# A change to a kernel

A Trainium2 kernel in raw Bass. Each change is traced through the code before it is run; then its result is given, and at the end why.

## The inputs

From the reference program:

~~~python
kernel_name = 'mk_xattn_seq_d2_seqx_r8_d05f78'
~~~

The reference program's inputs, by name, type and shape:

~~~text
x: float32 [16, 256, 160]
ctx_2048: float32 [16, 64, 256]
fside_S_0: float32 [256]
L0_xattn_W_q: float32 [160, 160]
L0_xattn_W_k: float32 [256, 160]
L0_xattn_W_v: float32 [256, 160]
L0_xattn_W_k_ip: float32 [256, 160]
L0_xattn_W_v_ip: float32 [256, 160]
L0_xattn_W_out: float32 [160, 160]
L0_xattn_b_out: float32 [160]
L1_xattn_Wq: float32 [160, 160]
L1_xattn_Wk: float32 [160, 256]
L1_xattn_Wv: float32 [160, 256]
L1_xattn_Wk_ip: float32 [160, 256]
L1_xattn_Wv_ip: float32 [160, 256]
L1_xattn_Wo: float32 [160, 160]
L1_xattn_bo: float32 [160]
~~~

## The kernel

This version passes the check below. Parts that the changes do not touch are left out, as marked.

~~~python
from contextlib import ExitStack
import numpy as np
import concourse.bass as bass
from concourse import mybir
F32 = mybir.dt.float32
BF16 = mybir.dt.bfloat16
ALU = mybir.AluOpType
ACT = mybir.ActivationFunctionType
AX_X = mybir.AxisListType.X
B, S, C, E, T = 16, 256, 160, 256, 64
H, D = 20, 8
N_IP = 4
PAIRS, R = H // 2, 2 * D
HC = C // 2
HP = PAIRS // 2
ROWS = B * S
NT = (T - N_IP, T)
M2 = (2 * NT[0], 2 * NT[1])
SCALE = float(D) ** -0.5
EPS2 = 1e-24
SEM_SCALE = 0.5
Q_PARTS = (0, 0, 0, 1, 1, 2)
K_PARTS = (0, 1, 2, 0, 1, 0)
KR = 16 * len(Q_PARTS)
KM = KR + 4
V_COLS, NUM0, SUM0, QUAD0, VW_COLS = 16, 16, 24, 26, 32
KE = 2
IP_ROW = 32
Z1 = IP_ROW + H * N_IP
STEPS_UNROLLED = 4
N_G = 2 * B
C_ID, C_KHH, C_MV0, C_MV1, C_MHH0, C_MHH1, C_QSEL, C_MVH, C_ONE, C_END = np.cumsum(
    [0, 128, 2, 16, 16, 2, 2, VW_COLS, 2 * H, 128]).tolist()
def constants():
# ... lines 35 to 38 left out
    for layer, (mv, mhh) in enumerate(((C_MV0, C_MHH0), (C_MV1, C_MHH1))):
        for row in range(M2[layer]):
            hh = row // NT[layer]
# ... lines 42 to 45 left out
    for half in range(2):
# ... lines 47 to 50 left out
    for layer in range(2):
        for part in range(2):
# ... lines 53 to 56 left out
class At:
    def __init__(self, base, i=None):
        self.base, self.i = base, i
    def n(self, mul=1, add=0):
        v = self.base * mul + add
        return v if self.i is None else self.i * (STEPS_UNROLLED * mul) + v
    def block(self, mul=1, add=0):
        v = self.base // 2 * mul + add
        return v if self.i is None else self.i * (STEPS_UNROLLED // 2 * mul) + v
    def plus(self, k):
        return At(self.base + k, self.i)
    @property
    def layer(self):
        return self.base // B
def need(eng, sem, n):
    if not isinstance(n, int) or n > 0:
# ... lines 73 to 109 stand in the diff
        def sem(name):
            return stack.enter_context(nc.semaphore(name))
        cst = sb("cst", [128, C_END])
        id16 = sb("id16", [128, 128], BF16)
        wq = [sb(f"wq{n}", [HC, 2, C]) for n in range(2)]
        wk = [sb(f"wk{n}", [128, KE, C]) for n in range(2)]
        wkip, wvip = sb("wkip", [128, KE, C]), sb("wvip", [128, KE, C])
# ... lines 117 to 124 left out
        ca = sb("ca", [128, KE, B * T])
        kt = [sb(f"kt{n}", [HC, 2, B, T]) for n in range(2)]
        vipt = sb("vipt", [HC, 2, B, N_IP])
        ipsq = sb("ipsq", [128, KE, B * N_IP])
        inv = sb("inv", [128, 4, B * N_IP])
        simw = sb("simw", [M2[0], B, 2, N_IP])
        qp = sb("qp", [HC, 3, 2, 2 * S], BF16)
        qr = sb("qr", [HC, 2 * S])
        kmk = sb("kmk", [HC, 2, 2, 128])
        kp = sb("kp", [HC, 3, 2, 2, 128], BF16)
        krem = sb("krem", [HC, 2, 2, 128])
        qs = sb("qs", [128, 2, PAIRS, 2 * S], BF16)
# ... lines 137 to 143 stand in the diff
        vb = [sb(f"vb{n}", [M2[n], 2, PAIRS, VW_COLS]) for n in range(2)]
        sim8 = sb("sim8", [M2[0], 2, N_IP])
        gram = sb("gram", [M2[0], 2, M2[0]])
        cw = sb("cw", [128, 2, KE, M2[0] + T + C])
        cw1 = sb("cw1", [128, 2, KE, M2[1]])
        vpb = sb("vpb", [HC, 2, 2, Z1])
        wz = sb("wz", [Z1, 2, C])
# ... lines 151 to 170 stand in the diff
            sem(n) for n in ("sc_ps", "red_done", "m_hi", "m_lo", "mt_ps", "mt_sb"))
        st_ps, exp_done, u_ps, w_done, core_done = (sem(n) for n in ("st_ps", "exp_done", "u_ps", "w_done", "core_done"))
        vk_ps, v_made, sim_made, gram_made, simv_made = (
            sem(n) for n in ("vk_ps", "v_made", "sim_made", "gram_made", "simv_made"))
        vpb_made, vw_ps, wz_made = sem("vpb_made"), sem("vw_ps"), sem("wz_made")
        ot_sb, ot_ps, r_made, stat_made, z_made = (sem(n) for n in ("ot_sb", "ot_ps", "r_made", "stat_made", "z_made"))
        ip_least, ip_q2, ip_half, ip_rsq, ip_fused, ip_max, ip_less, ip_exp, ip_sum, ip_rec, ip_z = (
            sem(n) for n in ("ip_least", "ip_q2", "ip_half", "ip_rsq", "ip_fused", "ip_max", "ip_less", "ip_exp", "ip_sum",
                             "ip_rec", "ip_z"))
        pool_chain, act_chain = sem("pool_chain"), sem("act_chain")
        zt_ps, zt_sb, y_ps, y_sb, out_done = (sem(n) for n in ("zt_ps", "zt_sb", "y_ps", "y_sb", "out_done"))
        ident = cst[:, C_ID:C_ID + 128]
        def stats(lo, hi):
            return stat[:, :, :, lo:hi].rearrange("p t a c -> p (t a) c")
        def by_head(ap):
# ... lines 186 to 191 stand in the diff
                return z_made, a.n(2, k + 1)
            if what == "sc":
                return red_done, a.n(6, 6 if k == 4 else k + 1)
            if what == "vk":
# ... lines 196 to 220 stand in the diff
                    if t in LOOPS:
                        if before_loop:
                            before_loop(t)
                        with eng.Fori(0, LOOPS[t]) as i:
                            for u in range(STEPS_UNROLLED):
                                body(At(t + u, i))
# ... lines 227 to 253 stand in the diff
            sp.dma_start(wo0[:, :], WO0).then_inc(rest_in, 16)
# ... lines 255 to 261 stand in the diff
                n = a.base % 2
                dst, src, first = ((cw[:, n, :, 0:M2[0] + T], ctx0, 0) if a.layer == 0
                                   else (cw1[:, n, :, :], ctx1, B))
                batch = fixed(sp, a.n(1, -first))
                need(sp, vk_ps, a.n(1, -1))
                sp.dma_start(dst, src[bass.ds(batch, 1)].rearrange("o p k t -> (o p) k t")).then_inc(cw_in[n], 16)
            def store(a, _):
                c = fixed(sp, a.n(S, -ROWS))
                sp.wait_ge(y_sb, a.n(1, 1))
                sp.dma_start(outT[:, :, bass.ds(c, S)], x[:, :, bass.ds(c, S)]).then_inc(out_done, 16)
            def stack_keys(a, _):
# ... lines 273 to 294 stand in the diff
        @block.tensor
        def _(pe):
            def accumulate(out, pairs_, sem_=None, **kw):
                for n, (l, r) in enumerate(pairs_):
# ... lines 299 to 325 stand in the diff
                    if a.base == 0:
                        pe.wait_ge(w_in, 32)
                        pe.wait_ge(x_in[0], 16)
                    elif a.base == 2:
                        pe.wait_ge(x_in[1], 16)
                    elif a.base == 4:
                        pe.wait_ge(x_in[2], 16)
                else:
                    pe.wait_ge(y_sb, a.block(2, 2 - B))
                bank = claim_bank(pe, "q", a, 0)
                rows = bass.ds(a.block(2 * S, -lay * ROWS), 2 * S)
                accumulate(ps[0:HC, bank, :], [(wq[lay][:, h, half * HC:(half + 1) * HC], x[:, h, rows])
                                               for h in range(2)], q_ps)
# ... lines 339 to 347 stand in the diff
                    c = b2 * S + tile * 128
                    last = nc.tensor.matmul(ps[:, bank, n * 128:(n + 1) * 128], qs[0:KR, slot, pair, c:c + 128],
                                            ks[a.layer][0:KR, slot, pair, b2, :], start=True, stop=True)
                last.then_inc(sc_ps, 1)
            def mt_(a, _):
                pe.wait_ge(m_lo, a.n(1, 1))
# ... lines 354 to 365 stand in the diff
                    pe.wait_ge(setup_sb, 12)
                need(pe, exp_done, a.n(5, c - 1))
                for n in range(2):
                    pair = 2 * c + n
                    last = nc.tensor.matmul(ps[0:m, 2 + (a.base + c) % 2, n * S:(n + 1) * S],
                                            ks[a.layer][0:KM, slot, pair, b2, 0:m],
                                            qs[0:KM, slot, pair, b2 * S:(b2 + 1) * S], start=True, stop=True)
                last.then_inc(st_ps, 1)
# ... lines 374 to 386 left out
            def pv(a, grp):
                if grp == 0:
                    need(pe, ot_sb, a.n(1, 0))
                    if a.base == 0:
                        pe.wait_ge(setup_sb, 12)
                    pe.wait_ge(v_made if a.layer else simv_made, a.n(1, 1))
# ... lines 393 to 396 left out
                for pair in group(grp):
                    last = nc.tensor.matmul(out_of(pair), vb[a.layer][:, a.base % 2, pair, :],
# ... lines 399 to 402 left out
            def quad(a, grp):
                pe.wait_ge(w_done, a.n(5, (2, 4, 5)[grp]))
                for pair in group(grp):
                    last = nc.tensor.matmul(out_of(pair), cst[0:M2[0], C_QSEL:C_QSEL + VW_COLS],
# ... lines 407 to 409 left out
            def vk(a, _):
                n = a.base % 2
                pe.wait_ge(cw_in[n], a.block(16, 16))
                if a.base in (0, B):
                    pe.wait_ge(rest_in, 16 * 12)
                bank = claim_bank(pe, "vk", a, 0)
# ... lines 416 to 421 left out
            def vw(a, _):
                pe.wait_ge(vpb_made, a.n(1, 1))
                bank = claim_bank(pe, "vw", a, 0)
                accumulate(ps[0:Z1, bank, 0:C], [(vpb[:, a.base % 2, h, :], wop[:, h, :]) for h in range(2)], vw_ps)
            def ot(a, tile):
                pe.wait_ge(ot_sb, a.n(1, 1))
                bank = claim_bank(pe, "ot", a, tile)
                for grp in range(3):
                    p = 32 * len(group(grp))
                    last = nc.tensor.transpose(ps[:, bank, grp * 128:grp * 128 + p],
                                               ots[0:p, grp, tile * 128:(tile + 1) * 128], cst[0:p, C_ID:C_ID + p])
                last.then_inc(ot_ps, 1)
            def zt_(a, _):
                if a.layer == 0:
                    pe.wait_ge(ip_z, a.n(1, 1))
                pe.wait_ge(z_made, a.n(2, 2))
                bank = claim_bank(pe, "zt", a, 0)
# ... lines 439 to 445 stand in the diff
                if a.layer == 0:
                    pe.wait_ge(wz_made, a.n(1, 1))
                bank = claim_bank(pe, "y", a, 0)
                for mh in range(2):
                    cols = slice(mh * HC, (mh + 1) * HC)
                    if a.layer == 0:
                        ops = [(wo0[:, cols], zt[:, 0, :]), (wz[:, a.base % 2, cols], zt[0:Z1, 1, :])]
                    else:
# ... lines 454 to 488 stand in the diff
                nc.scalar.copy(ots[:, 0:2, :].rearrange("p a b -> p (a b)"), ps[:, 6, :])
                nc.scalar.copy(ots[0:64, 2, :], ps[0:64, 7, 0:S]).then_inc(ot_sb, 1)
# ... lines 491 to 504 stand in the diff
                nc.scalar.copy(kp[:, 1, :, :, :].rearrange("p a b c -> p (a b c)"), krem[:, :, :, :].rearrange("p a b c -> p (a b c)")).then_inc(k_m, 1)
            def exp(a, c):
                m = M2[a.layer]
                act.wait_ge(st_ps, a.n(5, c + 1))
                if c == 0:
                    need(act, core_done, a.n(1, -1))
                nc.scalar.activation(pt[0:m, a.base % 2, 2 * c:2 * c + 2, :].rearrange("p a b -> p (a b)"),
                                     ps[0:m, 2 + (a.base + c) % 2, :], ACT.Exp, scale=SCALE).then_inc(exp_done, 1)
            def rsq(a, _):
                act.wait_ge(ip_q2, a.n(1, 1))
                nc.scalar.activation(e40[:, 2, :], e40[:, 1, :], ACT.Ln).then_inc(act_chain, 1)
                act.wait_ge(act_chain, a.n(1, 2))
                nc.scalar.activation(e40[:, 3, :], e40[:, 2, :], ACT.Exp, scale=-0.5).then_inc(ip_rsq, 1)
            def ipe(a, _):
                act.wait_ge(ip_less, a.n(1, 1))
# ... lines 520 to 527 stand in the diff
                bank = bank_of("zt", a, 0)
                if a.layer == 0:
                    nc.scalar.copy(zt[:, 0, :], ps[:, bank, 0:S])
                    nc.scalar.copy(zt[0:Z1, 1, :], ps[0:Z1, bank, S:2 * S]).then_inc(zt_sb, 1)
# ... lines 532 to 544 stand in the diff
            last.then_inc(sq_made, 1)
            dve.wait_ge(w_in, 32)
            dve.wait_ge(zeroed, 3)
            for n, col in ((0, C_MHH0), (1, C_MHH1)):
                for ring in range(2):
                    nc.vector.tensor_copy(vb[n][:, ring, :, SUM0:SUM0 + 2],
                                          cst[0:M2[n], col:col + 2].unsqueeze(1).broadcast_to([M2[n], PAIRS, 2])).then_inc(vsum, 1)
            def qr_(a, _):
                half = a.base % 2
# ... lines 554 to 557 left out
            def w(a, c):
# ... lines 559 to 562 left out
                nc.vector.tensor_tensor(wt[:, r, 2 * c:2 * c + 2, :].rearrange("p a b -> p (a b)"),
                                        ps[0:M2[0], 4 + (a.base + c) % 2, :],
                                        pt[0:M2[0], r, 2 * c:2 * c + 2, :].rearrange("p a b -> p (a b)"),
                                        ALU.mult).then_inc(w_done, 1)
            def on(a, tile):
                dve.wait_ge(ot_ps, a.n(2, tile + 1))
                o = ps[:, bank_of("ot", a, tile), 0:PAIRS * VW_COLS].rearrange("p (a c) -> p a c", c=VW_COLS)
                if tile == 0:
                    need(dve, z_made, a.n(2, 0))
                nc.vector.reciprocal(rs[:, tile, :, :], o[:, :, SUM0:SUM0 + 2]).then_inc(r_made, 1)
# ... lines 573 to 581 stand in the diff
            def red(a, f):
                nt = NT[a.layer]
                dve.wait_ge(sc_ps, a.n(5, f + 1))
                if f == 0:
                    need(dve, m_lo, a.n(1, 0))
# ... lines 587 to 594 left out
            def neg(a, _):
# ... lines 596 to 598 left out
                nc.vector.tensor_scalar(mc[:, :, 0, :, :], src, -1.0, None, ALU.mult).then_inc(m_hi, 1)
                dve.wait_ge(m_hi, a.n(1, 1))
                for tile in range(2):
                    last = nc.vector.scalar_tensor_tensor(mc[:, tile, 1, :, :], src[:, tile], -1.0, mc[:, tile, 0, :, :],
                                                          ALU.mult, ALU.subtract)
                last.then_inc(m_lo, 1)
            def ipa(a, _):
                dve.wait_ge(stat_made, a.n(2, 2))
                need(dve, ip_fused, a.n(1, 0))
                nc.vector.scalar_tensor_tensor(by_head(e40[:, 0, :]), stats(8, 10), EPS2, stats(8, 10),
                                               ALU.mult, ALU.mult).then_inc(ip_least, 1)
# ... lines 610 to 614 left out
            def ipm(a, _):
                dve.wait_ge(ip_fused, a.n(1, 1))
                nc.vector.tensor_reduce(e40[:, 7, :], e160[:, 0, :, :], AX_X, ALU.max).then_inc(ip_max, 1)
            def ipr(a, _):
# ... lines 619 to 622 left out
            def vprep(a, _):
# ... lines 624 to 636 left out
                nc.vector.tensor_tensor(sim8[:, :, :], o[:, NT[0]:T].unsqueeze(1).broadcast_to([m, 2, N_IP]),
                                        simw[:, bass.ds(a.n(), 1), :, :].rearrange("p o h n -> p (o h) n"),
                                        ALU.mult).then_inc(sim_made, 1)
                nc.vector.tensor_tensor(gram[:, r, :].rearrange("p (h t) -> p h t", h=2),
                                        o[:, 0:NT[0]].unsqueeze(1).broadcast_to([m, 2, NT[0]]),
                                        cst[0:m, C_MHH0:C_MHH0 + 2].unsqueeze(2).broadcast_to([m, 2, NT[0]]),
                                        ALU.mult).then_inc(gram_made, 1)
# ... lines 644 to 647 left out
            def wz_(a, _):
                dve.wait_ge(vw_ps, a.n(1, 1))
                need(dve, y_ps, a.n(1, -1))
                nc.vector.tensor_tensor(wz[:, a.base % 2, :], ps[0:Z1, bank_of("vw", a, 0), 0:C], wrem[:, :],
                                        ALU.add).then_inc(wz_made, 1)
            def ysb(a, _):
                dve.wait_ge(y_ps, a.n(1, 1))
                bank = bank_of("y", a, 0)
                rows = bass.ds(a.n(S, -a.layer * ROWS), S)
                for mh in range(2):
                    last = nc.vector.scalar_tensor_tensor(x[:, mh, rows], ps[0:HC, bank, mh * S:(mh + 1) * S],
                                                          bo[:, a.layer, mh:mh + 1], x[:, mh, rows], ALU.add, ALU.add)
                last.then_inc(y_sb, 1)
            run(DVE_STEP, {"qr": qr_, "w": w, "on": on, "red": red, "neg": neg, "ipa": ipa, "ipm": ipm, "ipr": ipr, "vprep": vprep,
                           "wz": wz_, "ysb": ysb})(dve)
# ... lines 663 to 689 stand in the diff
                need(pool, k_l, a.block(1, 0))
                bs = bass.ds(a.n(1, -lay * B), 2)
                mask = cst[0:HC, C_KHH:C_KHH + 2].unsqueeze(1).unsqueeze(3)
                for half in range(2):
                    out = kmk[:, half, :, :]
                    last = tt(out[:, :, 0:2 * nt].rearrange("p b (h t) -> p b h t", h=2),
                              kt[lay][:, half, bs, 0:nt].unsqueeze(2).broadcast_to([HC, 2, 2, nt]),
                              mask.broadcast_to([HC, 2, 2, nt]), ALU.mult)
                    if lay == 0:
                        last = tt(out[:, :, 2 * nt:].rearrange("p b (h t) -> p b h t", h=2),
                                  kt[0][:, half, bs, nt:T].unsqueeze(2).broadcast_to([HC, 2, 2, N_IP]),
                                  mask.broadcast_to([HC, 2, 2, N_IP]), ALU.mult)
                last.then_inc(k_mask, 1)
            def flat(ap):
                return ap.rearrange("p a b c -> p (a b c)")
            def kr(a, _):
                pool.wait_ge(k_h, a.block(1, 1))
                tt(flat(krem[:, :, :, :]), flat(kmk[:, :, :, :]), flat(kp[:, 0, :, :, :]), ALU.subtract).then_inc(k_r, 1)
            def kl(a, _):
                pool.wait_ge(k_m, a.block(1, 1))
                tt(flat(kp[:, 2, :, :, :]), flat(krem[:, :, :, :]), flat(kp[:, 1, :, :, :]), ALU.subtract).then_inc(k_l, 1)
            def ql(a, _):
                half = a.base % 2
                pool.wait_ge(q_m, a.n(1, 1))
                tt(qp[:, 2, half, :], qr[:, :], qp[:, 1, half, :], ALU.subtract).then_inc(q_l, 1)
            def linked(a, per, k, ins):
                ins.then_inc(pool_chain, 1)
                pool.wait_ge(pool_chain, a.n(per, k))
            IPC = 7
            def ipb(a, _):
# ... lines 720 to 723 left out
                ins = tt(r2, r, r, ALU.mult)
# ... lines 725 to 733 left out
                tt(e160[:, 0, :, :], e160[:, 0, :, :], e160[:, 1, :, :], ALU.add).then_inc(ip_fused, 1)
            def ipd(a, _):
                pool.wait_ge(ip_max, a.n(1, 1))
                tt(e160[:, 1, :, :], e160[:, 0, :, :], e40[:, 7, :].unsqueeze(2).broadcast_to([128, 2 * H, N_IP]),
                   ALU.subtract).then_inc(ip_less, 1)
            def ipz(a, _):
                pool.wait_ge(ip_rec, a.n(1, 1))
                if a.base == 0:
# ... lines 742 to 750 stand in the diff
                    else:
                        linked(a, IPC, 7, ins)
            def vpb_(a, _):
                if a.base == 0:
                    pool.wait_ge(zeroed, 3)
                need(pool, vw_ps, a.n(1, -1))
                for half in range(2):
                    last = tt(vpb[:, a.base % 2, half, IP_ROW:].rearrange("p (h n) -> p h n", n=N_IP),
                              vipt[:, half, bass.ds(a.n(), 1), :].broadcast_to([HC, H, N_IP]),
                              cst[0:HC, C_MVH + half * H:C_MVH + (half + 1) * H].unsqueeze(2).broadcast_to([HC, H, N_IP]),
# ... lines 761 to 767 stand in the diff
    import concourse.bacc as bacc
    from concourse.bass_utils import run_bass_kernel_spmd
# ... lines 770 to 776 stand in the diff
    text = ctx[..., :NT[0]]
    wo = np.asarray(L0_xattn_W_out)
    wrem = np.zeros((Z1, C), np.float32)
    wrem[:C - 128] = wo[128:]
    consts, ones_rows, ident16 = constants()
# ... lines 782 to 787 left out
        "WQ": np.stack([tiles(wq0, HC), tiles(wq1, HC)]),
        "WK": np.stack([tiles(wk0, 128), tiles(wk1, 128)]),
        "WKIP": tiles(np.asarray(L0_xattn_W_k_ip)[:, perm], 128),
        "WV": np.stack([tiles(L0_xattn_W_v, 128), tiles(np.asarray(L1_xattn_Wv).T, 128)]),
        "WVIP": tiles(L0_xattn_W_v_ip, 128),
# ... lines 793 to 811 left out
~~~

## The check

Each version is built for the chip and then run in the instruction-level simulator with its race detector on. The run must end, and the outputs must be finite and agree with the reference within bounds. A version can fail by a data race, a semaphore race, a deadlock, NaN or inf, wrong values, a read of memory that it has not written, or a refusal by the build. The simulator fills memory that was never written with NaN and refuses most reads of bytes that still belong to an earlier tile. The race detector takes semaphore waits and drains, with what follows from them, as order. Queue order serves between TensorE's matmuls and transposes, except in the row-tile case below; on another engine it does not order a compute instruction's write after an earlier compute instruction's read, whatever the distance. It also counts as data races, when nothing orders them, two engines on one PSUM bank and 32-partition quadrant, reads included; two matmuls from different row tiles of one tiling mode into one bank and quadrant; and two Pool instructions in which different Q7 cores both read or both write the same 16 partitions, the cores being counted from each operand's start partition. A wait on an engine's compute instruction covers its earlier compute instructions. Most reads of SBUF or PSUM bytes last written under another tensor's name are refused, padding included.

## Change 1, to the kernel above

~~~diff
--- before.py
+++ after.py
@@ -73,37 +73,65 @@
         eng.wait_ge(sem, n)
 def fixed(eng, v):
     return v if isinstance(v, int) else eng.snap(v)
-PE_STEP = [("st", 0, 0), ("st", 0, 1), ("q", 3, 0), ("u", 0, 0), ("ot", -1, 0), ("st", 0, 2), ("ot", -1, 1),
-           ("u", 0, 1), ("pv", 0, 0), ("sc", 1, 0), ("sc", 1, 1), ("st", 0, 3), ("u", 0, 2), ("quad", 0, 0),
-           ("sc", 1, 2), ("sc", 1, 3), ("st", 0, 4), ("u", 0, 3), ("pv", 0, 1), ("sc", 1, 4), ("vk", 1, 0),
-           ("u", 0, 4), ("quad", 0, 1), ("pv", 0, 2), ("mt", 1, 0), ("zt", -1, 0), ("vw", 0, 0),
-           ("quad", 0, 2), ("y", -1, 0)]
-ACT_STEP = [("otev", -1, 0), ("exp", 0, 0), ("qh", 3, 0), ("exp", 0, 1), ("kh", 3, 0), ("qm", 3, 0), ("exp", 0, 2),
-            ("rsq", -1, 0), ("exp", 0, 3), ("exp", 0, 4), ("ipe", -1, 0), ("km", 3, 0), ("mtev", 1, 0),
-            ("ztev", -1, 0)]
-DVE_STEP = [("qr", 3, 0), ("w", 0, 0), ("on", -1, 0), ("on", -1, 1), ("ipa", -1, 0), ("w", 0, 1), ("red", 1, 0),
-            ("red", 1, 1), ("w", 0, 2), ("red", 1, 2), ("ipm", -1, 0), ("red", 1, 3), ("w", 0, 3), ("red", 1, 4), ("neg", 1, 0), ("ipr", -1, 0),
-            ("vprep", 1, 0), ("w", 0, 4), ("wz", 0, 0), ("ysb", -1, 0)]
-POOL_STEP = [("kmask", 3, 0), ("ql", 3, 0), ("ipb", -1, 0), ("kr", 3, 0), ("ipd", -1, 0), ("vpb", 0, 0),
-             ("ipz", -1, 0), ("kl", 3, 0)]
-SP_STEP = [("cwd", 2, 0), ("kd", 2, 0), ("mtd", 1, 0), ("qd", 3, 0), ("outd", -1, 0)]
+PE_STEP = [
+    [("st", 0, 0), ("st", 0, 1), ("y", -2, 0), ("u", 0, 0), ("st", 0, 2), ("q", 3, 0), ("setup", 3, 0), ("u", 0, 1),
+     ("sc", 1, 0), ("st", 0, 3), ("sc", 1, 1), ("u", 0, 2), ("pv", 0, 0), ("sc", 1, 2), ("st", 0, 4), ("quad", 0, 0),
+     ("sc", 1, 3), ("u", 0, 3), ("sc", 1, 4), ("ot", -1, 0), ("u", 0, 4), ("pv", 0, 1), ("ot", -1, 1), ("keys1", 1, 0),
+     ("vk", 1, 0), ("vw", -1, 0), ("mt", 1, 0), ("quad", 0, 1), ("zt", -1, 0), ("pv", 0, 2), ("quad", 0, 2)],
+    [("st", 0, 0), ("st", 0, 1), ("sc", 1, 0), ("sc", 1, 1), ("ot", -1, 0), ("ot", -1, 1), ("st", 0, 2), ("sc", 1, 2),
+     ("sc", 1, 3), ("st", 0, 3), ("vk", 1, 0), ("q", 3, 0), ("st", 0, 4), ("sc", 1, 4), ("pv", 0, 0), ("mt", 1, 0),
+     ("y", -2, 0), ("vw", -1, 0), ("pv", 0, 1), ("zt", -1, 0), ("pv", 0, 2)]]
+ACT_STEP = [
+    [("exp", 0, 0), ("exp", 0, 1), ("qh", 3, 0), ("kh", 3, 0), ("exp", 0, 2), ("qm", 3, 0), ("exp", 0, 3), ("km", 3, 0),
+     ("setup", 3, 0), ("iplen", 2, 0), ("exp", 0, 4), ("rsq", -1, 0), ("keys1", 1, 0), ("ipe", -1, 0), ("mtev", 1, 0),
+     ("ztev", -1, 0), ("otev", 0, 0)],
+    [("exp", 0, 0), ("exp", 0, 1), ("rsq", -1, 0), ("ipe", -1, 0), ("exp", 0, 2), ("kh", 3, 0), ("exp", 0, 3), ("qh", 3, 0),
+     ("exp", 0, 4), ("qm", 3, 0), ("km", 3, 0), ("mtev", 1, 0), ("ztev", -1, 0), ("otev", 0, 0)]]
+DVE_STEP = [
+    [("ysb", -2, 0), ("w", 0, 0), ("qr", 3, 0), ("w", 0, 1), ("red", 1, 0), ("red", 1, 1), ("w", 0, 2), ("red", 1, 2),
+     ("red", 1, 3), ("w", 0, 3), ("red", 1, 4), ("neg", 1, 0), ("on", -1, 0), ("w", 0, 4), ("on", -1, 1), ("vprep", 1, 0),
+     ("ipa", -1, 0), ("wz", -1, 0), ("ipm", -1, 0), ("ipr", -1, 0)],
+    [("red", 1, 0), ("red", 1, 1), ("on", -1, 0), ("on", -1, 1), ("ipa", -1, 0), ("red", 1, 2), ("red", 1, 3),
+     ("ipm", -1, 0), ("vprep", 1, 0), ("qr", 3, 0), ("red", 1, 4), ("neg", 1, 0), ("ipr", -1, 0), ("ysb", -2, 0), ("wz", -1, 0)]]
+POOL_STEP = [
+    [("ql", 3, 0), ("kr", 3, 0), ("kl", 3, 0), ("iplen", 2, 0), ("vpb", -1, 0), ("ipb", -1, 0), ("ipd", -1, 0),
+     ("ipz", -1, 0), ("kmask", 4, 0)],
+    [("ipb", -1, 0), ("ipd", -1, 0), ("kr", 3, 0), ("vpb", -1, 0), ("ipz", -1, 0), ("ql", 3, 0), ("kl", 3, 0), ("kmask", 4, 0)]]
+SP_STEP = [[("cwd", 2, 0), ("qd", 3, 0), ("kd", 3, 0), ("mtd", 1, 0), ("outd", -2, 0)],
+           [("cwd", 2, 0), ("outd", -2, 0), ("mtd", 1, 0), ("qd", 3, 0), ("kd", 3, 0)]]
 FILLS = ("q", "ot", "sc", "vk", "mt", "zt", "vw", "y")
+SHARED_BANKS = ((0, 1), (0, 1, 4, 5))
 LAYER0_ONLY = ("u", "quad", "vw", "w", "wz", "rsq", "ipe", "ipr", "ipa", "ipb", "ipm", "ipd", "vpb", "ipz")
 LAYER1_ONLY = ("outd",)
 BY_BLOCK = ("kh", "km", "kmask", "kr", "kl", "kd")
-FIRST_STEP, LAST_STEP = -3, N_G
-LOOPS = {1: 3, B + 1: 3}
+ONCE = ("setup", "iplen", "keys1")
+FIRST_STEP, LAST_STEP = -4, N_G + 1
+LOOPS = {3: 2, B + 2: 2}
 def present(what, g):
-    if not 0 <= g < N_G or (what in BY_BLOCK and g % 2):
+    if not 0 <= g < N_G or (what in BY_BLOCK and g % 2) or (what == "qd" and g % 2 == 0) or (what in ONCE and g):
         return False
     return not ((what in LAYER0_ONLY and g >= B) or (what in LAYER1_ONLY and g < B))
-def fill_order():
-    return [(w, t + d, k) for t in range(FIRST_STEP, LAST_STEP + 1) for w, d, k in PE_STEP
-            if w in FILLS and present(w, t + d)]
+def stages_of(steps, t):
+    return [(w, d, k) for w, d, k in steps[t >= B] if present(w, t + d)]
+def bank_users():
+    order, plan, last, turn = [], {}, {}, 0
+    for t in range(FIRST_STEP, LAST_STEP + 1):
+        banks = SHARED_BANKS[t >= B]
+        for w, d, k in stages_of(PE_STEP, t):
+            if w in FILLS:
+                bank, turn = banks[turn % len(banks)], turn + 1
+            elif w == "u":
+                bank = 4 + (t + d + k) % 2
+            else:
+                continue
+            f = (w, t + d, k)
+            order.append((t, f))
+            plan[f] = bank, last.get(bank)
+            last[bank] = f
+    return order, plan
 def xattn_kernel(nc, xT, ctxT, ctx0, ctx1, side, WQ, WK, WKIP, WV, WVIP, WO0, WREM, WOP, WO1, BO,
                  consts, ones_rows, ident16, outT):
-    order = fill_order()
-    number = {f: n for n, f in enumerate(order)}
+    order, plan = bank_users()
     with ExitStack() as stack:
         def sb(name, shape, dt=F32):
             return stack.enter_context(nc.sbuf_tensor(name, shape, dt))
@@ -137,7 +165,7 @@
         ks = [sb(f"ks{n}", [128, 2, PAIRS, 2, 128], BF16) for n in range(2)]
         mx = sb("mx", [128, 2, PAIRS, 2])
         mc = sb("mc", [128, 2, 2, 2, PAIRS], BF16)
-        mt = sb("mt", [8 * PAIRS, 2, 128], BF16)
+        mt = sb("mt", [4 * PAIRS, 2, S], BF16)
         ipraw = sb("ipraw", [128, 4, 2, PAIRS, 2 * N_IP])
         pt = sb("pt", [128, 2, PAIRS, S])
         wt = sb("wt", [M2[0], 2, PAIRS, S])
@@ -151,20 +179,20 @@
         ots = sb("ots", [128, 3, S])
         rs = sb("rs", [128, 2, PAIRS, 2])
         stat = sb("stat", [128, 2, PAIRS, 12])
-        z = sb("z", [128, 2, C + H * N_IP])
+        z = sb("z", [128, 2, 2, C + H * N_IP])
         zt = sb("zt", [128, 2, S])
         e40 = sb("e40", [128, 8, 2 * H])
         e160 = sb("e160", [128, 3, 2 * H, N_IP])
         ps = stack.enter_context(nc.psum_tensor("ps", [128, 8, 512], F32))
-        w_in, c_in, k_in, rest_in = sem("w_in"), sem("c_in"), sem("k_in"), sem("rest_in")
+        w_in, rest_in = sem("w_in"), sem("rest_in")
+        c_in, kv_in = [sem(f"c_in{n}") for n in range(2)], [sem(f"kv_in{n}") for n in range(2)]
         x_in = [sem(f"x_in{n}") for n in range(3)]
         rows_in = sem("rows_in")
         zeroed, vsum, sq_made = sem("zeroed"), sem("vsum"), sem("sq_made")
         setup_ps, setup_sb, inv_step, simw_made = sem("setup_ps"), sem("setup_sb"), sem("inv_step"), sem("simw_made")
         q_ps, q_h, q_r, q_m, q_l = (sem(f"q_{n}") for n in ("ps", "h", "r", "m", "l"))
         k_mask, k_h, k_r, k_m, k_l = (sem(f"k_{n}") for n in ("mask", "h", "r", "m", "l"))
-        q_stacked = [sem(f"q_stacked{n}") for n in range(2)]
-        k_stacked = sem("k_stacked")
+        q_stacked, k_stacked = sem("q_stacked"), sem("k_stacked")
         m_stacked = [sem(f"m_stacked{n}") for n in range(2)]
         cw_in = [sem(f"cw_in{n}") for n in range(2)]
         sc_ps, red_done, m_hi, m_lo, mt_ps, mt_sb = (
@@ -186,6 +214,8 @@
             return ap.rearrange("p (a h) -> p a h", h=2)
         def consumed(f, a):
             what, k = f[0], f[2]
+            if what == "u":
+                return w_done, a.n(5, k + 1)
             if what == "q":
                 return q_r, a.n(1, 1)
             if what == "ot":
@@ -196,25 +226,21 @@
                 return (gram_made if a.layer == 0 else v_made), a.n(1, 1)
             return {"mt": mt_sb, "zt": zt_sb, "vw": wz_made, "y": y_sb}[what], a.n(1, 1)
         def bank_of(what, a, k):
-            return number[what, a.base, k] % 2
+            return plan[what, a.base, k][0]
         def claim_bank(pe, what, a, k):
-            base = a.base
             if a.i is None:
-                n = number[what, base, k]
-                if n >= 2:
-                    f = order[n - 2]
-                    pe.wait_ge(*consumed(f, At(f[1])))
-                return n % 2
-            n = number[what, base + STEPS_UNROLLED, k]
-            f = order[n - 2]
-            pe.wait_ge(*consumed(f, At(f[1] - STEPS_UNROLLED, a.i)))
-            assert number[what, base, k] % 2 == n % 2
-            return n % 2
-        def run(step_list, stages, before_loop=None, after_step=None):
+                bank, before = plan[what, a.base, k]
+                if before:
+                    pe.wait_ge(*consumed(before, At(before[1])))
+                return bank
+            bank, before = plan[what, a.base + STEPS_UNROLLED, k]
+            pe.wait_ge(*consumed(before, At(before[1] - STEPS_UNROLLED, a.i)))
+            assert bank == plan[what, a.base, k][0]
+            return bank
+        def run(steps, stages, before_loop=None):
             def body(t):
-                for what, d, k in step_list:
-                    if present(what, t.base + d):
-                        stages[what](t.plus(d), k)
+                for what, d, k in stages_of(steps, t.base):
+                    stages[what](t.plus(d), k)
             def program(eng):
                 t = FIRST_STEP
                 while t <= LAST_STEP:
@@ -227,27 +253,25 @@
                         t += STEPS_UNROLLED * LOOPS[t]
                     else:
                         body(At(t))
-                        if after_step and t in after_step:
-                            after_step[t]()
                         t += 1
             return program
         block = stack.enter_context(nc.Block())
         @block.sync
         def _(sp):
+            sp.dma_start(x[:, :, 0:2 * S], xT[:, :, 0:2 * S]).then_inc(x_in[0], 16)
+            sp.dma_start(wq[0][:, :, :], WQ[0]).then_inc(w_in, 16)
             sp.dma_start(cst[:, :], consts).then_inc(w_in, 16)
-            sp.dma_start(wq[0][:, :, :], WQ[0]).then_inc(w_in, 16)
-            sp.dma_start(x[:, :, 0:2 * S], xT[:, :, 0:2 * S]).then_inc(x_in[0], 16)
-            sp.dma_start(wkip[:, :, :], WKIP).then_inc(k_in, 16)
-            sp.dma_start(id16[:, :], ident16).then_inc(rest_in, 16)
+            sp.dma_start(wvip[:, :, :], WVIP).then_inc(kv_in[1], 16)
             for n in range(2):
                 for slot in range(2):
                     for b2 in range(2):
                         sp.dma_start(ks[n][KR:KM, slot, :, b2, :],
                                      ones_rows[n].unsqueeze(1).broadcast_to([4, PAIRS, 128])).then_inc(rows_in, 16)
-            sp.dma_start(x[:, :, 2 * S:4 * S], xT[:, :, 2 * S:4 * S]).then_inc(x_in[1], 16)
             for n in range(2):
                 sp.dma_start(cw[:, n, :, M2[0] + T:], WV[0]).then_inc(rest_in, 16)
-            sp.dma_start(wvip[:, :, :], WVIP).then_inc(k_in, 16)
+            sp.dma_start(id16[:, :], ident16).then_inc(rest_in, 16)
+            sp.dma_start(x[:, :, 2 * S:4 * S], xT[:, :, 2 * S:4 * S]).then_inc(x_in[1], 16)
+            sp.dma_start(wk[1][:, :, :], WK[1]).then_inc(rest_in, 16)
             sp.dma_start(wop[:, :, :], WOP).then_inc(rest_in, 16)
             sp.dma_start(wrem[:, :], WREM).then_inc(rest_in, 16)
             sp.dma_start(fside[:, :], side).then_inc(rest_in, 16)
@@ -255,7 +279,6 @@
             sp.dma_start(bo[:, :, :], BO).then_inc(rest_in, 16)
             sp.dma_start(wq[1][:, :, :], WQ[1]).then_inc(rest_in, 16)
             sp.dma_start(wo1[:, :, :], WO1).then_inc(rest_in, 16)
-            sp.dma_start(wk[1][:, :, :], WK[1]).then_inc(rest_in, 16)
             sp.dma_start(wv1[:, :, :], WV[1]).then_inc(rest_in, 16)
             sp.dma_start(x[:, :, 4 * S:], xT[:, :, 4 * S:]).then_inc(x_in[2], 16)
             def load_context(a, _):
@@ -273,22 +296,16 @@
                 sp.wait_ge(k_l, a.block(1, 1))
                 slot = a.base // 2 % 2
                 for j, part in enumerate(K_PARTS):
-                    for half in range(2):
-                        sp.dma_start(ks[a.layer][16 * j:16 * j + 16, slot, half * HP:(half + 1) * HP, :, :],
-                                     kp[:, part, half, :, :]).then_inc(k_stacked, 16)
+                    sp.dma_start(ks[a.layer][16 * j:16 * j + 16, slot, :, :, :], kp[:, part]).then_inc(k_stacked, 16)
             def stack_queries(a, _):
-                half, slot = a.base % 2, a.base // 2 % 2
                 sp.wait_ge(q_l, a.n(1, 1))
+                slot = a.base // 2 % 2
                 for j, part in enumerate(Q_PARTS):
-                    sp.dma_start(qs[16 * j:16 * j + 16, slot, half * HP:(half + 1) * HP, :],
-                                 qp[:, part, half, :]).then_inc(q_stacked[half], 16)
+                    sp.dma_start(qs[16 * j:16 * j + 16, slot, :, :], qp[:, part]).then_inc(q_stacked, 16)
             def stack_maxima(a, _):
                 sp.wait_ge(mt_sb, a.n(1, 1))
                 slot, b2 = a.base // 2 % 2, a.base % 2
-                for tile in range(2):
-                    c = b2 * S + tile * 128
-                    sp.dma_start(qs[KR:KM, slot, :, c:c + 128],
-                                 mt[4 * PAIRS * tile:4 * PAIRS * (tile + 1), b2, :]).then_inc(m_stacked[b2], 16)
+                sp.dma_start(qs[KR:KM, slot, :, b2 * S:(b2 + 1) * S], mt[:, b2, :]).then_inc(m_stacked[b2], 16)
             run(SP_STEP, {"cwd": load_context, "outd": store, "kd": stack_keys, "qd": stack_queries,
                           "mtd": stack_maxima})(sp)
             sp.wait_ge(out_done, 16 * B)
@@ -299,27 +316,34 @@
                     last = nc.tensor.matmul(out, l, r, start=(n == 0), stop=(n == len(pairs_) - 1), **kw)
                 if sem_ is not None:
                     last.then_inc(sem_, 1)
-            def project_keys(layer):
+            def project_keys(layer, n):
                 for half in range(2):
-                    for n in range(2):
-                        accumulate(ps[0:HC, 2 + 2 * half + n, :],
-                                   [(wk[layer][:, e, half * HC:(half + 1) * HC], ca[:, e, n * 512:(n + 1) * 512])
-                                    for e in range(KE)], setup_ps)
-            pe.wait_ge(c_in, 32)
-            project_keys(0)
+                    accumulate(ps[0:HC, 2 + 2 * half + n, :],
+                               [(wk[layer][:, e, half * HC:(half + 1) * HC], ca[:, e, n * 512:(n + 1) * 512])
+                                for e in range(KE)], setup_ps)
             ipc = ca[:, :, :].rearrange("p k (b t) -> p k b t", t=T)[:, :, :, T - N_IP:]
-            pe.wait_ge(k_in, 32)
-            for w, bank in ((wkip, 6), (wvip, 7)):
+            def project_prompts(w, bank):
                 for half in range(2):
                     accumulate(ps[0:HC, bank, half * 64:(half + 1) * 64],
                                [(w[:, e, half * HC:(half + 1) * HC], ipc[:, e]) for e in range(KE)], setup_ps)
-            pe.wait_ge(w_in, 32)
-            pe.wait_ge(sq_made, 1)
-            accumulate(ps[0:128, 7, 128:192], [(cst[:, C_ONE:C_ONE + 128], ipsq[:, e, :]) for e in range(KE)], setup_ps)
-            def late_setup():
+            pe.wait_ge(c_in[0], 32)
+            project_keys(0, 0)
+            pe.wait_ge(c_in[1], 16)
+            pe.wait_ge(kv_in[0], 16)
+            project_prompts(wkip, 6)
+            def setup(a, _):
+                project_keys(0, 1)
+                pe.wait_ge(kv_in[1], 16)
+                project_prompts(wvip, 7)
+                pe.wait_ge(w_in, 32)
+                pe.wait_ge(sq_made, 1)
+                accumulate(ps[0:128, 7, 128:192], [(cst[:, C_ONE:C_ONE + 128], ipsq[:, e, :]) for e in range(KE)],
+                           setup_ps)
+            def keys1(a, _):
                 pe.wait_ge(setup_sb, 8)
                 pe.wait_ge(rest_in, 16 * 12)
-                project_keys(1)
+                for n in range(2):
+                    project_keys(1, n)
             def q(a, _):
                 half, lay = a.base % 2, a.layer
                 if lay == 0:
@@ -339,9 +363,8 @@
             def sc(a, f):
                 slot, b2 = a.base // 2 % 2, a.base % 2
                 if f == 0:
-                    for half in range(2):
-                        pe.wait_ge(q_stacked[half], a.block(16 * len(Q_PARTS), 16 * len(Q_PARTS)))
-                    pe.wait_ge(k_stacked, a.block(32 * len(K_PARTS), 32 * len(K_PARTS)))
+                    pe.wait_ge(q_stacked, a.block(16 * len(Q_PARTS), 16 * len(Q_PARTS)))
+                    pe.wait_ge(k_stacked, a.block(16 * len(K_PARTS), 16 * len(K_PARTS)))
                 bank = claim_bank(pe, "sc", a, f)
                 units = [(f // 2, 4 * (f % 2) + n) for n in range(4)] if f < 4 else [(n // 2, 8 + n % 2) for n in range(4)]
                 for n, (tile, pair) in enumerate(units):
@@ -354,12 +377,14 @@
                 if a.base == 0:
                     pe.wait_ge(rest_in, 16 * 12)
                 bank = claim_bank(pe, "mt", a, 0)
-                nc.tensor.transpose(ps[0:8 * PAIRS, bank, 0:64].bitcast(BF16),
-                                    mc[:, :, :, :, :].rearrange("p t a b c -> p (t a b c)"), id16[:, :]).then_inc(mt_ps, 1)
+                for tile in range(2):
+                    last = nc.tensor.transpose(ps[0:4 * PAIRS, bank, tile * 64:(tile + 1) * 64].bitcast(BF16),
+                                               mc[:, tile].rearrange("p a b c -> p (a b c)"), id16[:, :])
+                last.then_inc(mt_ps, 1)
             def st(a, c):
                 slot, b2, m = a.base // 2 % 2, a.base % 2, M2[a.layer]
                 if c == 0:
-                    pe.wait_ge(m_stacked[b2], a.block(32, 32))
+                    pe.wait_ge(m_stacked[b2], a.block(16, 16))
                     if a.base in (0, B):
                         pe.wait_ge(rows_in, 16 * 8)
                 if a.base == 0 and c == 0:
@@ -439,7 +464,7 @@
                 for tile in range(2):
                     for h, (lo, hi) in enumerate(((0, 128), (128, C + H * N_IP)) if a.layer == 0 else ((0, HC), (HC, C))):
                         last = nc.tensor.transpose(ps[0:hi - lo, bank, h * S + tile * 128:h * S + (tile + 1) * 128],
-                                                   z[:, tile, lo:hi], ident)
+                                                   z[:, a.base % 2, tile, lo:hi], ident)
                 last.then_inc(zt_ps, 1)
             def y(a, _):
                 pe.wait_ge(zt_sb, a.n(1, 1))
@@ -454,35 +479,44 @@
                         ops = [(wo1[:, h, cols], zt[0:HC, h, :]) for h in range(2)]
                     accumulate(ps[0:HC, bank, mh * S:(mh + 1) * S], ops, y_ps if mh else None)
             def settle(t):
-                n = number[[(w, t + d, k) for w, d, k in PE_STEP if w in FILLS and present(w, t + d)][0]]
-                for f in order[n - 2:n]:
-                    pe.wait_ge(*consumed(f, At(f[1])))
+                last = {plan[f][0]: f for step, f in order if step < t}
+                for bank in SHARED_BANKS[t >= B]:
+                    pe.wait_ge(*consumed(last[bank], At(last[bank][1])))
             run(PE_STEP, {"q": q, "sc": sc, "mt": mt_, "st": st, "u": u, "pv": pv, "quad": quad, "vk": vk, "vw": vw,
-                          "ot": ot, "zt": zt_, "y": y}, settle, {-2: late_setup})(pe)
+                          "ot": ot, "zt": zt_, "y": y, "setup": setup, "keys1": keys1}, settle)(pe)
         @block.scalar
         def _(act):
             nc.scalar.preload_act_table_set("natural_log_exp_and_others")
-            act.dma_start(ca[:, :, :], ctxT).then_inc(c_in, 16)
-            act.dma_start(wk[0][:, :, :], WK[0]).then_inc(c_in, 16)
-            def keep_keys(layer):
+            for n in range(2):
+                cols = slice(n * 8 * T, (n + 1) * 8 * T)
+                act.dma_start(ca[:, :, cols], ctxT[:, :, cols]).then_inc(c_in[n], 16)
+                if n == 0:
+                    act.dma_start(wk[0][:, :, :], WK[0]).then_inc(c_in[0], 16)
+                    act.dma_start(wkip[:, :, :], WKIP).then_inc(kv_in[0], 16)
+            def keep_keys(layer, n, first):
                 for half in range(2):
-                    for n in range(2):
-                        act.wait_ge(setup_ps, (9 if layer else 0) + 2 * half + n + 1)
-                        nc.scalar.copy(kt[layer][:, half, 8 * n:8 * n + 8, :],
-                                       ps[0:HC, 2 + 2 * half + n, :].rearrange("p (b t) -> p b t", t=T)).then_inc(setup_sb, 1)
-            keep_keys(0)
-            act.wait_ge(setup_ps, 6)
-            act.wait_ge(setup_sb, 4)
+                    act.wait_ge(setup_ps, first + half)
+                    nc.scalar.copy(kt[layer][:, half, 8 * n:8 * n + 8, 0:NT[layer]],
+                                   ps[0:HC, 2 + 2 * half + n, :].rearrange("p (b t) -> p b t", t=T)[:, :, 0:NT[layer]]
+                                   ).then_inc(setup_sb, 1)
+            keep_keys(0, 0, 1)
+            act.wait_ge(setup_ps, 4)
             for half in range(2):
                 nc.scalar.copy(kt[0][:, half, :, T - N_IP:],
                                ps[0:HC, 6, half * 64:(half + 1) * 64].rearrange("p (b t) -> p b t", t=N_IP)).then_inc(setup_sb, 1)
-            act.wait_ge(setup_ps, 9)
-            nc.scalar.copy(vipt[:, :, :, :].rearrange("p h b t -> p (h b t)"), ps[0:HC, 7, 0:128]).then_inc(setup_sb, 1)
-            nc.scalar.copy(inv[:, 0, :], ps[:, 7, 128:192]).then_inc(setup_sb, 1)
-            act.wait_ge(inv_step, 1)
-            nc.scalar.activation(inv[:, 1, :], inv[:, 0, :], ACT.Ln).then_inc(act_chain, 1)
-            act.wait_ge(act_chain, 1)
-            nc.scalar.activation(inv[:, 1, :], inv[:, 1, :], ACT.Exp, scale=-0.5).then_inc(inv_step, 1)
+            def setup(a, _):
+                keep_keys(0, 1, 5)
+                act.wait_ge(setup_ps, 9)
+                nc.scalar.copy(vipt[:, :, :, :].rearrange("p h b t -> p (h b t)"), ps[0:HC, 7, 0:128]).then_inc(setup_sb, 1)
+                nc.scalar.copy(inv[:, 0, :], ps[:, 7, 128:192]).then_inc(setup_sb, 1)
+            def iplen(a, _):
+                act.wait_ge(inv_step, 1)
+                nc.scalar.activation(inv[:, 1, :], inv[:, 0, :], ACT.Ln).then_inc(act_chain, 1)
+                act.wait_ge(act_chain, 1)
+                nc.scalar.activation(inv[:, 1, :], inv[:, 1, :], ACT.Exp, scale=-0.5).then_inc(inv_step, 1)
+            def keys1(a, _):
+                for n in range(2):
+                    keep_keys(1, n, 10 + 2 * n)
             def otev(a, _):
                 act.wait_ge(core_done, a.n(1, 1))
                 need(act, ot_ps, a.n(2, 0))
@@ -491,14 +525,14 @@
             def qh(a, _):
                 half = a.base % 2
                 act.wait_ge(q_ps, a.n(1, 1))
-                need(act, q_stacked[half], a.block(16 * len(Q_PARTS), 0))
+                need(act, q_stacked, a.block(16 * len(Q_PARTS), 0))
                 nc.scalar.copy(qp[:, 0, half, :], ps[0:HC, bank_of("q", a, 0), :]).then_inc(q_h, 1)
             def qm(a, _):
                 act.wait_ge(q_r, a.n(1, 1))
                 nc.scalar.copy(qp[:, 1, a.base % 2, :], qr[:, :]).then_inc(q_m, 1)
             def kh(a, _):
                 act.wait_ge(k_mask, a.block(1, 1))
-                need(act, k_stacked, a.block(32 * len(K_PARTS), 0))
+                need(act, k_stacked, a.block(16 * len(K_PARTS), 0))
                 nc.scalar.copy(kp[:, 0, :, :, :].rearrange("p a b c -> p (a b c)"), kmk[:, :, :, :].rearrange("p a b c -> p (a b c)")).then_inc(k_h, 1)
             def km(a, _):
                 act.wait_ge(k_r, a.block(1, 1))
@@ -520,8 +554,8 @@
                 nc.scalar.activation(e160[:, 2, :, :], e160[:, 1, :, :], ACT.Exp).then_inc(ip_exp, 1)
             def mtev(a, _):
                 act.wait_ge(mt_ps, a.n(1, 1))
-                need(act, m_stacked[a.base % 2], a.block(32, 0))
-                nc.scalar.copy(mt[:, a.base % 2, :], ps[0:8 * PAIRS, bank_of("mt", a, 0), 0:64].bitcast(BF16)).then_inc(mt_sb, 1)
+                need(act, m_stacked[a.base % 2], a.block(16, 0))
+                nc.scalar.copy(mt[:, a.base % 2, :], ps[0:4 * PAIRS, bank_of("mt", a, 0), 0:128].bitcast(BF16)).then_inc(mt_sb, 1)
             def ztev(a, _):
                 act.wait_ge(zt_ps, a.n(1, 1))
                 need(act, y_ps, a.n(1, 0))
@@ -532,13 +566,14 @@
                 else:
                     nc.scalar.copy(zt[0:HC, :, :], ps[0:HC, bank, :].rearrange("p (a b) -> p a b", a=2)).then_inc(zt_sb, 1)
             run(ACT_STEP, {"otev": otev, "qh": qh, "qm": qm, "kh": kh, "km": km, "exp": exp, "rsq": rsq, "ipe": ipe,
-                           "mtev": mtev, "ztev": ztev}, None, {-2: lambda: keep_keys(1)})(act)
+                           "mtev": mtev, "ztev": ztev, "setup": setup, "iplen": iplen, "keys1": keys1})(act)
         @block.vector
         def _(dve):
             for n in range(2):
                 nc.vector.memset(vb[n][:, :, :, :], 0.0).then_inc(zeroed, 1)
             nc.vector.memset(vpb[:, :, :, 0:IP_ROW], 0.0).then_inc(zeroed, 1)
-            dve.wait_ge(c_in, 32)
+            dve.wait_ge(c_in[0], 32)
+            dve.wait_ge(c_in[1], 16)
             ipc = ca[:, :, :].rearrange("p k (b t) -> p k b t", t=T)[:, :, :, T - N_IP:]
             for e in range(KE):
                 last = nc.vector.tensor_tensor(ipsq[:, e, :].rearrange("p (b t) -> p b t", t=N_IP), ipc[:, e], ipc[:, e], ALU.mult)
@@ -573,9 +608,9 @@
                 if a.layer == 0:
                     need(dve, ip_fused, a.n(1, 0))
                     nc.vector.tensor_copy(stat[:, tile, :, :], o[:, :, NUM0:NUM0 + 12]).then_inc(stat_made, 1)
-                need(dve, zt_ps, a.n(1, 0))
+                need(dve, zt_ps, a.n(1, -1))
                 dve.wait_ge(r_made, a.n(2, tile + 1))
-                nc.vector.tensor_tensor(z[:, tile, 0:C].rearrange("p (a b c) -> p a b c", b=2, c=D),
+                nc.vector.tensor_tensor(z[:, a.base % 2, tile, 0:C].rearrange("p (a b c) -> p a b c", b=2, c=D),
                                         o[:, :, 0:R].rearrange("p a (b c) -> p a b c", c=D),
                                         rs[:, tile, :, :].unsqueeze(3).broadcast_to([128, PAIRS, 2, D]),
                                         ALU.mult).then_inc(z_made, 1)
@@ -663,27 +698,30 @@
         @block.gpsimd
         def _(pool):
             tt = nc.gpsimd.tensor_tensor
-            pool.wait_ge(setup_sb, 8)
-            nc.gpsimd.tensor_scalar(inv[:, 0, :], inv[:, 0, :], EPS2, None, ALU.max).then_inc(inv_step, 1)
-            pool.wait_ge(inv_step, 2)
-            tt(inv[:, 2, :], inv[:, 1, :], inv[:, 1, :], ALU.mult).then_inc(inv_step, 1)
-            pool.wait_ge(inv_step, 3)
-            tt(inv[:, 2, :], inv[:, 2, :], inv[:, 0, :], ALU.mult).then_inc(inv_step, 1)
-            pool.wait_ge(inv_step, 4)
-            nc.gpsimd.tensor_scalar(inv[:, 2, :], inv[:, 2, :], -0.5 * SEM_SCALE, 1.5 * SEM_SCALE,
-                                    ALU.mult, ALU.add).then_inc(inv_step, 1)
-            pool.wait_ge(inv_step, 5)
-            tt(inv[:, 3, :], inv[:, 2, :], inv[:, 1, :], ALU.mult).then_inc(inv_step, 1)
-            pool.wait_ge(inv_step, 6)
-            pool.wait_ge(w_in, 32)
-            for hh in range(2):
-                last = nc.gpsimd.tensor_scalar(simw[:, :, hh, :], inv[0:M2[0], 3, :].rearrange("p (b n) -> p b n", n=N_IP),
-                                               cst[0:M2[0], C_MHH0 + hh:C_MHH0 + hh + 1], None, ALU.mult)
-            last.then_inc(simw_made, 1)
+            def iplen(a, _):
+                pool.wait_ge(setup_sb, 8)
+                nc.gpsimd.tensor_scalar(inv[:, 0, :], inv[:, 0, :], EPS2, None, ALU.max).then_inc(inv_step, 1)
+                pool.wait_ge(inv_step, 2)
+                tt(inv[:, 2, :], inv[:, 1, :], inv[:, 1, :], ALU.mult).then_inc(inv_step, 1)
+                pool.wait_ge(inv_step, 3)
+                tt(inv[:, 2, :], inv[:, 2, :], inv[:, 0, :], ALU.mult).then_inc(inv_step, 1)
+                pool.wait_ge(inv_step, 4)
+                nc.gpsimd.tensor_scalar(inv[:, 2, :], inv[:, 2, :], -0.5 * SEM_SCALE, 1.5 * SEM_SCALE,
+                                        ALU.mult, ALU.add).then_inc(inv_step, 1)
+                pool.wait_ge(inv_step, 5)
+                tt(inv[:, 3, :], inv[:, 2, :], inv[:, 1, :], ALU.mult).then_inc(inv_step, 1)
+                pool.wait_ge(inv_step, 6)
+                pool.wait_ge(w_in, 32)
+                for hh in range(2):
+                    last = nc.gpsimd.tensor_scalar(simw[:, :, hh, :], inv[0:M2[0], 3, :].rearrange("p (b n) -> p b n", n=N_IP),
+                                                   cst[0:M2[0], C_MHH0 + hh:C_MHH0 + hh + 1], None, ALU.mult)
+                last.then_inc(simw_made, 1)
             def kmask(a, _):
                 lay, nt = a.layer, NT[a.layer]
                 if a.base == 0:
                     pool.wait_ge(w_in, 32)
+                    pool.wait_ge(setup_sb, 4)
+                elif a.base == 2:
                     pool.wait_ge(setup_sb, 6)
                 elif a.base == B:
                     pool.wait_ge(setup_sb, 12)
@@ -742,9 +780,9 @@
                     pool.wait_ge(rest_in, 16 * 12)
                 share = e40[:, 6, :].rearrange("p (t h) -> p t h", t=2)
                 linked(a, IPC, 6, tt(share, share, fside[:, :].unsqueeze(2).broadcast_to([128, 2, H]), ALU.mult))
-                need(pool, zt_ps, a.n(1, 0))
+                need(pool, zt_ps, a.n(1, -1))
                 for tile in range(2):
-                    ins = tt(z[:, tile, C:].rearrange("p (a n) -> p a n", n=N_IP), e160[:, 2, tile * H:(tile + 1) * H, :],
+                    ins = tt(z[:, a.base % 2, tile, C:].rearrange("p (a n) -> p a n", n=N_IP), e160[:, 2, tile * H:(tile + 1) * H, :],
                              e40[:, 6, tile * H:(tile + 1) * H].unsqueeze(2).broadcast_to([128, H, N_IP]), ALU.mult)
                     if tile:
                         ins.then_inc(ip_z, 1)
@@ -761,7 +799,7 @@
                               ALU.mult)
                 last.then_inc(vpb_made, 1)
             run(POOL_STEP, {"kmask": kmask, "kr": kr, "kl": kl, "ql": ql, "ipb": ipb, "ipd": ipd,
-                            "ipz": ipz, "vpb": vpb_})(pool)
+                            "ipz": ipz, "vpb": vpb_, "iplen": iplen})(pool)
 def kernel(x, ctx_2048, fside_S_0, L0_xattn_W_q, L0_xattn_W_k, L0_xattn_W_v, L0_xattn_W_k_ip, L0_xattn_W_v_ip,
            L0_xattn_W_out, L0_xattn_b_out, L1_xattn_Wq, L1_xattn_Wk, L1_xattn_Wv, L1_xattn_Wk_ip, L1_xattn_Wv_ip,
            L1_xattn_Wo, L1_xattn_bo):
@@ -770,7 +808,7 @@
     def tiles(w, p):
         w = np.asarray(w)
         return w.reshape(-1, p, w.shape[1]).transpose(1, 0, 2)
-    perm = np.arange(C).reshape(2, HP, R).transpose(0, 2, 1).ravel()
+    perm = np.arange(C).reshape(HP, 2, R).transpose(1, 2, 0).ravel()
     wq0, wq1 = np.asarray(L0_xattn_W_q)[:, perm], np.asarray(L1_xattn_Wq).T[:, perm]
     wk0, wk1 = np.asarray(L0_xattn_W_k)[:, perm], np.asarray(L1_xattn_Wk).T[:, perm]
     ctx = np.asarray(ctx_2048).transpose(0, 2, 1).reshape(B, KE, 128, T).transpose(0, 2, 1, 3)
~~~

### Trace

1. The diff, in order:
 - Schedules: two step lists per engine. `kd` moves from d=2 to d=3, `kmask` from 3 to 4, `y`/`ysb`/`outd` to -2, `vw`/`wz`/`vpb` to -1, `otev` to 0. `qd` runs for odd g only. New stages `setup`, `iplen`, `keys1`.
 - Banks: `bank_users` plans 0,1 for steps below 16 and 0,1,4,5 from step 16. Loops start at 3 and 18, two trips each.
 - Buffers: `mt` becomes [40,2,256] bf16; `z` gains a ring of 2.
 - Semaphores: `c_in` and `kv_in` split; `q_stacked` becomes one; `k_stacked` counts 96 per block, `m_stacked` 16.
 - DMA: `kp[:, part]` and `qp[:, part]` go to `ks`/`qs` in one copy each; `perm` is changed to suit; load order changes.
 - PE: key and prompt projections are split over banks 2 to 7; two transposes for `mt`; `z` read by ring.
 - ACT, DVE, Pool: setup copies, the `inv` chain as a stage, waits on `zt_ps` at n(1,-1).

2. Does the new column order match the single DMA? `perm` gives partition r*5+hp and half = pair parity. Source order is r, hp, half; destination order is r, pair = 2*hp+half. They agree: 80 partitions by 2 halves against 16 rows by 10 pairs.

3. `mt`: each transpose yields 4*10 = 40 rows and 128 bf16 columns, that is 64 fp32 words at `tile * 64`. The copy reads words 0:128 as 256 bf16, which is S. The DMA maps 40 rows to 4 rows by 10 pairs. `m_stacked` needs one increment of 16 per block, and `a.block(16, 16)` asks for it. Consistent.

4. Setup counts. `setup_ps`: keys(0,0) give 1,2; `wkip` 3,4; keys(0,1) 5,6; `wvip` 7,8; squares 9; keys(1) 10 to 13. ACT waits on 1,2; 4; 5,6; 9; 10,11 and 12,13. `setup_sb` goes 2, 4, 6, 8, 12. `kmask(0)` at step -4 needs batches 0,1 and the prompts, hence 4. Batches 8 and up come after the wait on 6. `iplen` waits on 8. These meet.

5. Can the first-half context be read before it arrives? `pe.wait_ge(c_in[0], 32)` covers the first `ca` half and `wk[0]`; `c_in[1]` 16 comes before the prompts, which span both halves. DVE waits on both. Covered.

6. Bank plan, loop 3. A layer 0 step has 13 fills, four steps 52, even, so banks repeat. At step 3 the predecessor is the planned one of step 7 minus 4, and it lies at step 2, where y(0), ot(1) and the rest are present. Layer 1 from step 17: 12 fills, four steps 48, divisible by 4. y at step 21 is g=19, shifted to 15, and `y_sb` is asked for 16. `settle(18)` finds all four banks used in step 17. The first fill of bank 4 or 5 at step 16 waits on `w_done` through the plan. Nothing open there.

7. Order inside a layer 0 step: y(t-2) claims after mt of step t-1, q after zt, sc0 after y(t-2), whose `ysb` is first on DVE; sc1 needs `q_r` of q(t+3), and `qr` stands second to third on DVE with `qh` after exp 1. st2 needs only exp 0. No cycle is seen.

8. `z` ring: `on(g)` writes slot g%2 and waits `zt_ps` for g-1, so zt(g-2) has read it. Pool `ipz` waits the same. `wz` waits `y_ps` g-1, so y(g-2) is done. Closed.

9. `q_stacked` on one semaphore: can a later block's increments fill an earlier wait? `qh` waits `a.block(96, 0)` before rewriting `qp`, so all six copies of the previous block have landed. `kh` does likewise for `kp`.

10. Slot reuse in `qs`: `qd` runs at even t for g=t+3, block (t+2)/2, and rewrites the slot of block (t-2)/2, last read by st(t-1). `q_l` depends on `q_ps` of q(t+3), issued in PE step t after st(t-1). The Trainium skill states that matmuls complete in program order, so that reuse is ordered.

11. Slot reuse in `ks`: `kd` now runs at odd t for g=t+3. Take t=1: g=4, block 2, slot `a.base // 2 % 2` = 0. What still reads slot 0 of `ks[0]`? st(1, c) has block 0, slot 0, b2=1, and runs in the same step 1. The former d=2 ran kd(4) at step 2, beyond st(1). So every st(1, c) must be covered by `sp.wait_ge(k_l, a.block(1, 1))`, value 3.

12. Follow `k_l` = 3 back. `kl(4)` waits `k_m` = 3, incremented by `km(4)` in ACT step 1. The layer 0 ACT list reads exp0, exp1, qh, kh, exp2, qm, exp3, km, ..., exp4. exp3 of g=1 waits `st_ps` >= 5+4 = 9, which covers st(1,0) to st(1,3). st(1,4) raises `st_ps` to 10 and is awaited only by exp4, which comes after km.

13. Does another wait in the chain reach st(1,4)? Pool before `kl`: `ql` waits `q_m`, earlier on ACT than km; `kr` waits `k_h`. `q_r` on DVE for q(4) follows w(1,0) only. `kmask(4)` belongs to step 0. SP before `kd` in step 1: cwd(3) waits `vk_ps` 2, from PE step 0; qd(4) is absent as g is even. The rest of SP belongs to step 0. On PE, st4 follows st3, sc(2,1), u2, pv0 and sc(2,2), so it can be well behind st3. None reaches it.

14. The bytes: the DMA writes `ks[0][16j:16j+16, 0, :, :, :]`, rows 0 to 95, every pair and both b2. st(1,4) reads `ks[0][0:KM, 0, pair, 1, 0:120]` for pairs 8 and 9. They overlap, with no order between read and DMA write. A step in the loop is the same: t=5, kd(8) is block 4, slot 0, and st(5,4) reads block 2, slot 0. The last layer 0 case is t=11, kd(14) against st(11,4). With layer 1 lists km follows exp4, so the gap is closed there.

15. Weighing: arithmetic, counts, banks and loop shifts hold in the printed lines. The fault is the moved `kd`, unordered with the last score matmul of the same step, first at step 1 and independent of timing for a happens-before detector. Wrong values would require the DMA actually to win, which is less certain. The forecast is a data race on `ks`.

Verdict before the run: it fails with a data race (chance of passing: 6 in 100).

### Result

The version failed with a data race.

~~~text
RaceCondition: Single-core race (core 0)
WRITE(ks0) without proper synchronization with prior op READ(ks0) which is PE instruction #147, but this WRITE is only synchronized with PE instructions through #133. The current op is SDMA packets on HWDGE queue of SP (qSPDynamicHW) engines 0,1,2,3,4,5,6,7,8,9,10,11,12,13,14,15 (#56 on engine 0).
Prior Instruction I-719 :  PE Matmult wait:S[exp_done]>=8 out=[dt.float32@ps_set+1536:[[4096, 120], [1, 256]]] in=[dt.bfloat16@qs_set+4352:[[10240, 100], [1, 256]], dt.bfloat16@ks0_set+2176:[[5120, 100], [1, 120]]] start_tensor_calc=True stop_tensor_calc=True tile_size=(128, 128) tile_position=(0, 0) 
Current Instruction I-117 :  SP DMACopy wait:S[k_l]>=3 out=[dt.bfloat16@ks0_set:[[5120, 16], [512, 5], [1, 512]]] in=[dt.bfloat16@kp_set:[[1536, 80], [1, 1], [1, 512]]] queue=qSPDynamicHW mode=Copy oob_is_err=True cce_op=AluOpType.bypass single_packet=False ant_dge_precooked=False  update:S[k_stacked]+=16
~~~

## Trying a fix

Steps 11 to 14 found it: `S[k_l]>=3` is `kd(4)`, and PE #147, with `S[exp_done]>=8` and `ks0_set+2176`, is `st(1, 4)`, pair 8, b2=1. Order reaches only #133. `kd` can itself await block b-2's last score: `st_ps` 10b-10.

~~~diff
--- before.py
+++ after.py
@@ -295,4 +295,5 @@
             def stack_keys(a, _):
                 sp.wait_ge(k_l, a.block(1, 1))
+                need(sp, st_ps, a.block(10, -10))
                 slot = a.base // 2 % 2
                 for j, part in enumerate(K_PARTS):
~~~

For `kd(4)` the count is 10, which only `st(1, 4)` completes; blocks 0 and 1 skip the wait, and each loop trip adds 20. No cycle is seen: `st(t, 4)` needs only stacks issued earlier, and `mt` follows it on PE. At block 8 the wait is early but harmless. Later steps of this large change have not run yet, so a hidden second fault is the main risk. Chance of passing: 77 in 100.

The patched version passed the check.

The run confirms that order from `st_ps` to `kd` closes the race and that no second fault hid behind it; the patched version was not run on a chip. It cures the fault and gives up the overlap of `kd` with `st(t, 4)`. "At block 8 the wait is early": it is needless there and at block 9, whose `ks[1]` slots have no earlier reader. Moving `km` behind exp 4 in the layer 0 list would also put the read before `k_l`; that was not run.

## Why change 1 failed

The rule comes from the check's text: a DMA write needs order, through semaphore waits or drains and what follows from them, after every earlier read of the same bytes by an engine's instruction. The original kernel ran `kd(4)` in step 2, behind the step 1 `mtd` on SP, and its `km` also followed exp 4.

A chip could be harmed: no wait holds the DMA back for that read, while PE may still have sc, u and pv work before `st(1,4)`. The Trainium skill's architecture page says that the engines run in parallel and synchronize only through semaphores.

The trace in hindsight. The forecast was right, by the real cause; steps 11 to 14 decided it and hold. Recounted: 13 layer 0 fills and 12 from step 17; `setup_sb` 2, 4, 6, 8, 12; last layer 0 case t=11, since kd(16) at t=13 writes `ks[1]`. The result settles the doubt over another covering wait: none reached the read. The patched version keeps the rings, counts, transposes and loop shifts of steps 2 to 10, so its pass supports them in the simulator.

To carry over. When a stage that overwrites a ring slot, or a stage that its waits lead back to, is moved against the slot's readers, follow its waits and the waits before it back through each engine's list. Together they must cover the last read of that slot, even one that stands late in the same step.
